# A change to a kernel

A Trainium2 kernel in raw Bass. Each change is traced through the code before it is run; then its result is given, and at the end why.

## The inputs

From the reference program:

~~~python
kernel_name = 'mk_gps_d1_gnn_r8_08c565'
~~~

The reference program's inputs, by name, type and shape:

~~~text
x: float32 [6250, 256]
src: int32 [100000]
dst: int32 [100000]
edge_attr_64: float32 [100000, 64]
node_vec1: float32 [6250, 1]
L0_gnn_W_self: float32 [256, 256]
L0_gnn_W_func: float32 [256, 256]
L0_gnn_W_att: float32 [1, 576]
L0_mix_Wq: float32 [256, 256]
L0_mix_bq: float32 [256]
L0_mix_Wk: float32 [256, 256]
L0_mix_bk: float32 [256]
L0_mix_Wv: float32 [256, 256]
L0_mix_bv: float32 [256]
L0_mix_Wo: float32 [256, 256]
L0_mix_bo: float32 [256]
L0_mix_W1: float32 [256, 1024]
L0_mix_b1: float32 [1024]
L0_mix_W2: float32 [1024, 256]
L0_mix_b2: float32 [256]
L0_mix_ln1_g: float32 [256]
L0_mix_ln1_b: float32 [256]
L0_mix_ln2_g: float32 [256]
L0_mix_ln2_b: float32 [256]
L0_ffn_router_w1: float32 [256, 128]
L0_ffn_router_b1: float32 [128]
L0_ffn_router_w2: float32 [128, 6]
L0_ffn_router_b2: float32 [6]
L0_ffn_expert_w1: float32 [6, 256, 256]
L0_ffn_expert_b1: float32 [6, 256]
L0_ffn_expert_w2: float32 [6, 256, 256]
L0_ffn_expert_b2: float32 [6, 256]
L0_ffn_expert_w3: float32 [6, 256, 256]
L0_ffn_expert_b3: float32 [6, 256]
~~~

## The kernel

This version passes the check below. Parts that the changes do not touch are left out, as marked.

~~~python
from contextlib import ExitStack
import concourse.bass as bass
from concourse import mybir
F32 = mybir.dt.float32
I32 = mybir.dt.int32
U32 = mybir.dt.uint32
BF16 = mybir.dt.bfloat16
F32R = mybir.dt.float32r
ALU = mybir.AluOpType
ACT = mybir.ActivationFunctionType
AX = mybir.AxisListType
N, D = 6250, 256
E, ED = 100000, 64
R = 125
GROUP = 2 * R
GROUPS = N // GROUP
BLOCKS = N // R
LISTS = E // R
KEYS = 8
STEPS = 850
QS, CS = 85, 10
JH = CS // 2
LROW = CS * R
RUN = 17
# ... lines 25 to 35 stand in the diff
EXPERTS = 6
PART = 3
ZS = STEPS // GROUPS
AHEAD = 10
STOCK = 8
APART = 1e3
# ... lines 42 to 49 left out
PRODUCTS = [("blocks", 0, 0), ("blocks", 0, 1)] + [(kind, g, j) for i in range(1, GROUPS + 1) for kind, g, j in
            [("func", i - 1, 0), ("func", i - 1, 1), ("kv", i - 1, 0), ("kv", i - 1, 1)]
            + ([("index", i - 8, 0)] if 8 <= i < 12 else [])] + [("spread", k, h) for k in range(PART) for h in range(2)]
SLOT = {p: n for n, p in enumerate(PRODUCTS)}
READ_BY = {"func": "scored", "kv": "p1_phi", "index": "a_done", "blocks": "spread"}
# ... lines 55 to 63 left out
T = 128
# ... lines 65 to 71 left out
TILES = tuple((2 * GROUP * n + EXPERTS * (T - 1)) // T for n in PARTS)
# ... lines 73 to 75 left out
PART_OF = [k for k, n in enumerate(PARTS) for _ in range(n)]
TPART = [k for k, n in enumerate(TILES) for _ in range(n)]
# ... lines 78 to 88 left out
def freed(eng, sem, count):
    if not (isinstance(count, int) and count <= 0):
        eng.wait_ge(sem, count)
def repeated(eng, n, body, first=0, peeled=1):
    for i in range(first, first + peeled):
        body(i)
    with eng.Fori(first + peeled, n) as i:
        body(i)
def build(nc, x, src, dst, attr, wselfT, wfuncT, wfunc, att_nodes, att_edge, wq, wk, wv, wo, w1, w2,
# ... lines 98 to 100 left out
    with ctx:
        def sb(name, shape, dt=F32, stack=ctx):
            return stack.enter_context(nc.sbuf_tensor(name, shape, dt))
        sems = {}
        def s(name):
            if name not in sems:
                sems[name] = ctx.enter_context(nc.semaphore(name))
            return sems[name]
        xn_rows = nc.dram_tensor("xn_rows", (N, D), F32).ap()
        xnT_d = nc.dram_tensor("xnT_d", (GROUPS, 128, 2 * GROUP), F32).ap()
# ... lines 111 to 120 left out
        sorted_d = [nc.dram_tensor(f"sorted_d{p}", (n * (GROUPS - 1) * 128, D), F32).ap() for p, n in enumerate(FILLS)]
        y_d = [nc.dram_tensor(f"y_d{p}", (T * n, D), F32).ap() for p, n in enumerate(TILES)]
# ... lines 123 to 125 left out
        ident = sb("ident", [128, 128])
# ... lines 127 to 141 left out
        b1_c = sb("b1_c", [128, FC])
# ... lines 143 to 178 left out
        before = sb("before", [TABLES, 1])
        gates = sb("gates", [RUNS, TABLES + 2 + 3, RUN])
# ... lines 181 to 194 left out
        xn_in, xnT_in = w(0, [R, 2, D]), w(1, [128, 2, GROUP])
        f_self = w(1, [R, 2, D])
        n_x = [w(4 + k, [R, 2, D]) for k in range(LN)]
        n_xT = [w(k, [128, 2, GROUP]) for k in (2, 3, 0, 1)]
# ... lines 199 to 208 left out
        m_q, m_e, m_r, m_n = w(2, [128, 2, GROUP]), w(3, [128, 2, GROUP]), w(4, [128, 2, GROUP]), w(5, [128, 2, GROUP])
        m_z, m_y, m_yb, m_yT = w(6, [R, 2, D]), w(7, [R, 2, D]), w(8, [R, 2, D]), w(9, [128, 2, GROUP])
        m_h = w(10, [128, FC, GROUP], 4)
        m_z2, m_o = w(14, [R, 2, D]), w(15, [R, 2, D])
        c_x1, c_xT = [w(8, [R, 2, D]), w(9, [R, 2, D])], [w(10, [128, 2, GROUP]), w(11, [128, 2, GROUP])]
        c_rh = [w(12, [128, 2 * GROUP])[:, k * GROUP:(k + 1) * GROUP] for k in range(2)]
# ... lines 215 to 262 left out
        wo_s = sb("wo_s", [128, 2, D], stack=place)
        w1_s = sb("w1_s", [128, 2, FF], stack=place)
        w2_s = sb("w2_s", [128, FC, D], stack=place)
        kvbd = sb("kvbd", [128, 2, 128], stack=place)
        ksbd = sb("ksbd", [128, 2, 128], stack=place)
# ... lines 268 to 289 left out
        bank = [ctx.enter_context(nc.psum_tensor(f"bank{i}", [128, 512], F32)) for i in range(8)]
        def pt(b):
            return bank[b][:, 0:2 * GROUP].rearrange("p (c n) -> p c n", c=2)
        def pr_(b):
            return bank[b][0:R, :].rearrange("p (j n) -> p j n", j=2)
        def ph(b):
            return bank[b][:, :].rearrange("p (c n) -> p c n", c=2)
# ... lines 297 to 304 left out
            b = blocks_of_part(p - 1)
            z, m = k - TILE0[p] - BACK, TILES[p] - BACK
            return [] if z < 0 else [b[a] for a in range(z * len(b) // m, (z + 1) * len(b) // m)]
        def last_blocks():
            return blocks_of_part(len(PARTS) - 1)
        assert all(TILES[p] - BACK >= 2 * PARTS[p - 1] for p in range(1, len(PARTS)))
# ... lines 311 to 320 stand in the diff
        def _(sp):
            def load(sem, dst_, src_):
                sp.dma_start(dst_, src_).then_inc(s(sem), 16)
            def load_rows(sem, dst_, src_):
                for a, b in ((0, SPLIT), (SPLIT, R)):
                    sp.dma_start(dst_[a:b], src_[a:b]).then_inc(s(sem), 16)
            with nc.allow_non_contiguous_dma(reason="one index of each pair of edge tiles"):
# ... lines 328 to 362 left out
            def mix_weights(k):
                if k < 6:
                    load("w2_in", rv[:, k, :], rowvecs[k:k + 1, :].to_broadcast([R, D]))
                else:
                    to, src_ = ((wq_s[:], cols(wq)), (wo_s[:], cols(wo)), (w1_s[:], cols(w1)), (w2_s[:], cols(w2)),
                                (bv_bc[:], bkv[:, D:2 * D].to_broadcast([128, D])), (bq_c[:], bq), (b1_c[:], b1),
# ... lines 369 to 402 left out
            def relative_in(k):
                freed(sp, s("k_pe"), scored(k - 1, "s2"))
# ... lines 405 to 419 left out
            sp.wait_ge(s("kv_done"), 1)
# ... lines 421 to 436 left out
            fill_v = [t.rearrange("(g a p) d -> g p a d", a=FILLS[p], p=128) for p, t in enumerate(sorted_d)]
# ... lines 438 to 445 left out
            for i in range(GROUPS):
# ... lines 447 to 455 left out
                if i < GROUPS - 1:
                    run_in(2 * i + 3)
                    relative_in(2 * i + 3)
                    for p, n in enumerate(FILLS):
# ... lines 460 to 466 left out
            sp.wait_ge(s("m_q"), GROUPS)
# ... lines 468 to 515 left out
        def _(pool):
# ... lines 517 to 524 left out
            own.did(pool.memset(ident[:], 0.0))
            own.did(pool.memset(bmask[:], 1.0))
            own.settle()
            pool.affine_select(out=ident[:], in_=ident[:], compare_op=ALU.not_equal, fill=1.0, base=0,
# ... lines 529 to 590 left out
        def _(pe):
            def mm(o, l, r, first, last_, **kw):
                return pe.matmul(o, l, r, start=first, stop=last_, **kw)
            pe.wait_ge(s("tab_v"), 1)
            pe.wait_ge(s("consts"), 4)
            for c in range(CS):
                for k in range(KEYS):
                    last = mm(bank[1][0:QS, c:c + 1], below[:, k, c::CS], ones_p[0:LISTS // KEYS, 0:1], k == 0, k == KEYS - 1)
            last.then_inc(s("tab_ps"), 1)
            pe.wait_ge(s("w_in"), 16 * LOADS_EARLY)
            for c in range(2):
                for o in range(2):
                    last = mm(bank[0][:, 2 * c:2 * c + 2], wfunc_s[:, o, c * 128:(c + 1) * 128],
# ... lines 604 to 609 left out
            def its_bank(kind, g, j):
                return bank[ROTATION[SLOT[kind, g, j] % len(ROTATION)]]
            def bank_read(kind, g, j):
                n = SLOT[kind, g, j] - len(ROTATION)
                if n >= 0:
                    was, g0, j0 = PRODUCTS[n]
                    pe.wait_ge(s(READ_BY[was]), g0 + 1 if was == "index" else 2 * g0 + j0 + 1)
            def transposes(g):
                pe.wait_ge(s("normed"), g + 1)
                freed(pe, s("columns"), g)
                for c in range(2):
                    for j in range(2):
                        last = pe.transpose(pt(2)[:, c, j * R:(j + 1) * R], n_x[g % LN][:, j, c * 128:(c + 1) * 128],
                                            ident[0:R, 0:R])
                last.then_inc(s("turned"), 1)
            def func(g, j):
                pe.wait_ge(s("columns"), g + 1)
                bank_read("func", g, j)
                for c in range(2):
                    last = mm(its_bank("func", g, j)[0:R, 0:D + 2], n_xT[g % XB][:, c, j * R:(j + 1) * R], wfuncT_s[:, c, :],
                              c == 0, c == 1)
                last.then_inc(s("func"), 1)
            def kv_part(g, j):
                bank_read("kv", g, j)
                to = its_bank("kv", g, j)
                for c in range(2):
                    mm(to[0:R, :], n_xT[g % XB][:, c, j * R:(j + 1) * R], wkv_s[:, c, :], c == 0, False,
                       skip_group_check=True)
                last = mm(to[0:R, 0:D], ones_p[0:PART, 0:R], bk_p[:, PART, :], False, True, skip_group_check=True)
                last.then_inc(s("p1_kv"), 1)
            def kv_sum(g, j):
                pe.wait_ge(s("p1_phi"), 2 * g + j + 1)
                pe.wait_ge(s("p1_v"), 2 * g + j + 1)
                for c in range(2):
                    last = mm(bank[7][:, c * 129:(c + 1) * 129], p_phi[g % PB][:, j, c * 128:(c + 1) * 128],
                              p_v[g % PB][j][:, c, :], False, False, skip_group_check=True)
                last.then_inc(s("p1_sum"), 1)
            def index_columns(a):
                pe.wait_ge(s("l_done"), a // 2 + 1)
                bank_read("index", a, 0)
                for j in range(JH):
                    k = JH * (a % 2) + j
                    last = pe.transpose(its_bank("index", a, 0)[0:R, j * QS:(j + 1) * QS], (src_f, rel_l)[a // 2][:, k * R:(k + 1) * R],
                                        ident[0:QS, 0:QS])
                last.then_inc(s("a_ps"), 1)
            pe.wait_ge(s("v_ones"), 2 * PB + FB + 3)
            mm(bank[7][:, 0:258], zeros[:, 0:128], zeros[:, 0:258], True, False, skip_group_check=True)
            for i in range(GROUPS + 3):
# ... lines 658 to 666 left out
                if i == GROUPS + 2:
                    pe.wait_ge(s("scored"), 2 * GROUPS)
                    pe.transpose(bank[2][0:BLOCKS, 0:R], sc[:], ident[0:R, 0:R]).then_inc(s("look_ps"), 1)
# ... lines 670 to 672 left out
                if i == 0:
                    pe.wait_ge(s("tab_v"), 5)
                    for c in range(CS):
                        last = pe.transpose(its_bank("blocks", 0, c // JH)[0:BLOCKS, c % JH * QS:(c % JH + 1) * QS], blocks_oh[:, c, :],
                                            ident[0:QS, 0:QS])
                    last.then_inc(s("tab_ps"), 1)
            mm(bank[7][:, 0:258], zeros[:, 0:128], zeros[:, 0:258], False, True,
               skip_group_check=True).then_inc(s("kv_done"), 1)
            pe.wait_ge(s("spread"), 2)
            pe.wait_ge(s("s2_parts"), PART)
            for k in range(PART):
                for h in range(2):
                    bank_read("spread", k, h)
                    last = mm(its_bank("spread", k, h)[0:R, 0:JH * QS], s2_b[:, k, 0:R], spread[:, h * JH * QS:(h + 1) * JH * QS],
# ... lines 687 to 690 left out
            def queries(g):
                pe.wait_ge(s("m_xnT"), 16 * (g + 1))
                freed(pe, s("l_self"), g)
                for o in range(2):
                    for c in range(2):
                        last = mm(pt(0)[:, o, :], wq_s[:, c, o * 128:(o + 1) * 128], xnT_in[:, c, :], c == 0, c == 1)
                last.then_inc(s("m_q"), 1)
            def self_part(g):
                pe.wait_ge(s("m_qread"), 2 * (g + 1))
                pe.wait_ge(s("m_min"), 2 * (g + 1))
                for j in range(2):
                    for c in range(2):
                        last = mm(pr_(0)[:, j, :], xnT_in[:, c, j * R:(j + 1) * R], wself_s[:, c, :], c == 0, c == 1)
# ... lines 704 to 715 stand in the diff
                for j in range(2):
                    for c in range(2):
                        last = mm(pr_(1)[:, j, :], m_e[:, c, j * R:(j + 1) * R], wo_s[:, c, :], c == 0, c == 1)
# ... lines 719 to 735 stand in the diff
                    pe.wait_ge(s("m_hread"), g * 8 + 8)
                if j == 0 and h == 0:
                    freed(pe, s("m_z2"), g)
                for f in range(h * FC // 2, (h + 1) * FC // 2):
                    last = mm(pr_(7)[:, j, :], m_h[:, f, j * R:(j + 1) * R], w2_s[:, f, :], f == 0, f == FC - 1)
                if h == 1:
                    last.then_inc(s("m_d"), 1)
            def look_up(k):
                pe.wait_ge(s("k_dve"), scored(k, "oh"))
                for z in range(RUN):
                    q, c = divmod(RUN * k + z, CS)
                    last = mm(k_look[:, PART * z:PART * (z + 1)], rel_oh[0:R, z * R:z * R + 128], s2_p[:, c * QS + q, :], True, True)
                last.then_inc(s("k_pe"), 1)
            def turn_scores(k):
                pe.wait_ge(s("k_dve"), scored(k, "u1"))
                pe.transpose(k_turn, k_u[:], ident[0:R, 0:R]).then_inc(s("k_pe"), 1)
            def ends(k):
                pe.wait_ge(s("k_dve"), scored(k, "sb"))
                mm(k_ends[:, 0:RUN], k_b[:, 0:1], ident[0:RUN, 0:RUN], True, True)
                mm(k_ends[:, RUN:2 * RUN], k_b[:, R - 1:R], ident[0:RUN, 0:RUN], True, True).then_inc(s("k_pe"), 1)
            def carried(k):
                pe.wait_ge(s("k_dve"), scored(k, "row"))
                mm(k_col, k_rows[0:1, 0, :], ones_row[:, 0:1], True, True)
                mm(k_moved, ones_row[:, 0:R], k_rows[0:1, 2, :], True, True).then_inc(s("k_pe"), 1)
            def turn_back(k):
# ... lines 761 to 779 stand in the diff
                freed(pe, s("summed"), n - 1)
                mm(bank[3 + n % 2][0:R, 0:D + 1], onehot[:, n % AHEAD, :], ring[:, n % RING, 0:D + 1], True, True).then_inc(s("stepped"), 1)
            def steps(i, z0, z1):
                for z in range(z0, z1):
                    step(i * ZS + z)
            def body(i, more=True):
                steps(i, 0, 1)
                if more:
                    queries(i + 1)
# ... lines 789 to 792 left out
                if more:
                    attention(i + 1)
# ... lines 795 to 804 left out
                steps(i, 18, 20)
                down(i, 1, 0)
                steps(i, 20, 22)
                down(i, 1, 1)
                steps(i, 22, 30)
                if more:
# ... lines 811 to 820 stand in the diff
            for n in range(-LEAD, 0):
                scores(n)
            for i in range(GROUPS):
                body(i, i < GROUPS - 1)
            def residual(g):
                k = g % CBUF
# ... lines 827 to 829 left out
                mm(to, ident[0:R, 0:R], c_xn[k], True, False)
                pe.wait_ge(s("c_have"), 2 * g + 2)
                mm(to, ident[0:R, 0:R], c_self[k], False, True).then_inc(s("c_gnn"), 1)
            def norm_turn(g):
                pe.wait_ge(s("normed"), GROUPS + 2 * (g + 1))
                freed(pe, s("c_xT"), g)
                for c in range(2):
                    for j in range(2):
                        last = pe.transpose(pt(1)[:, c, j * R:(j + 1) * R],
                                            accv[:, 2 * g + j, c * 128:(c + 1) * 128], ident[0:R, 0:R])
                last.then_inc(s("c_T1"), 1)
            def router(g):
                pe.wait_ge(s("c_xT"), g + 1)
                freed(pe, s("c_lg"), g - 1)
                for c in range(2):
                    last = mm(bank[3 + 4 * (g % 2)][:, 0:GROUP], rw1_s[:, c, :], c_xT[g % 2][:, c, :], c == 0, c == 1)
                last.then_inc(s("c_rh_ps"), 1)
            def logits(g):
                pe.wait_ge(s("c_rh"), g + 1)
                for j in range(2):
                    last = mm(bank[3 + 4 * (g % 2)][0:R, 256 + 8 * j:256 + 8 * j + EXPERTS],
                              c_rh[g % 2][:, j * R:(j + 1) * R], rw2_s[:], True, True)
                last.then_inc(s("c_lg_ps"), 1)
            def ranks(p):
# ... lines 854 to 856 left out
                to = bank[RANKS_IN[p]]
                mm(to[0:R, 280:280 + n], tri, r_m[:, 0:n], True, False)
                mm(to[0:R, 280:280 + n], ones, r_cum[:, 0:n], False, True)
                mm(to[0:R, 272:272 + EXPERTS], ones, r_e[:, 0, :], True, True).then_inc(s("r_ps"), 1)
# ... lines 861 to 873 left out
            def choose(k):
                p = TPART[k]
                if p not in experts:
                    pe.wait_ge(s("slots"), p + 1)
                    _, experts[p] = nc.values_load_multi_w_load_instructions(
                        te_i[:, p * EPACK:(p + 1) * EPACK], engines=[mybir.EngineType.PE], min_val=0, max_val=(1 << 24) - 1,
                        skip_runtime_bounds_check_because="seven counts of five comparisons each, packed by route_slots")
                z = k - TILE0[p]
                return bass.ds(((experts[p][z % EPACK] >> (3 * (z // EPACK))) & 7).with_bounds(min_val=0, max_val=EXPERTS - 1), 1)
            def tile_turn(k):
                pe.wait_ge(s(f"third_in{k % 3}"), 16 * (2 * AIN[k % 3] + k // 3 + 1))
                freed(pe, s("g_xT"), k)
                for c in range(2):
                    for j in range(JT):
                        last = pe.transpose(ph(0)[:, c, j * 128:(j + 1) * 128], g_x[k % 3][:, j, c * 128:(c + 1) * 128],
                                            ident[:])
                last.then_inc(s("g_T"), 1)
            def layer1(k):
# ... lines 892 to 894 left out
                for o in range(2):
                    for c in range(2):
                        last = mm(ph(2 + k % 2)[:, o, 0:T], g_w1[k % 2][:, c, o * 128:(o + 1) * 128],
                                  g_xT[k % 2][:, c, 0:T], c == 0, c == 1)
                last.then_inc(s("g_h1"), 1)
            def layer2(k):
# ... lines 901 to 903 left out
                for o in range(2):
                    for c in range(2):
                        last = mm(ph(4 + k % 2)[:, o, 0:T], g_w2[k % 2][:, c, o * 128:(o + 1) * 128],
                                  g_h1[k % 2][:, c, 0:T], c == 0, c == 1)
                last.then_inc(s("g_h2"), 1)
            def layer3(k):
# ... lines 910 to 912 left out
                for j in range(JT):
                    for c in range(2):
                        last = mm(ph(6 + k % 2)[:, j, :], g_h2[k % 2][:, c, j * 128:(j + 1) * 128],
# ... lines 916 to 934 left out
        def _(act):
            def ln_rstd(g, var_ready, ln_done, rstd_done, v, l, r):
                act.wait_ge(s(var_ready), 2 * g + 2)
                act.activation(l[:], v[:, :, 1], ACT.Ln, bias=eps_c[:]).then_inc(s(ln_done), 1)
# ... lines 939 to 941 left out
            def n_rstd(g):
                m, l, r = (mv, lnv, rstd) if g % 2 == 0 else (mv2, lnv2, rstd2)
                act.wait_ge(s("var"), 2 * g + 2)
                act.activation(l[:], m[:, :, 1], ACT.Ln, bias=eps_c[:]).then_inc(s("ln"), 1)
# ... lines 946 to 948 left out
            def n_columns(g):
# ... lines 950 to 952 left out
                act.activation(n_xT[g % XB], pt(2), ACT.Copy).then_inc(s("columns"), 1)
            def func_copy(g, j):
# ... lines 955 to 957 left out
                of = bank[ROTATION[SLOT["func", g, j] % len(ROTATION)]]
                act.activation(f_s[g % FB][:, j, 0:D], of[0:R, 0:D], ACT.Copy).then_inc(s("f_done"), 1)
                act.activation(f_s[g % FB][:, j, D + 1:D + 2], of[0:R, D:D + 1], ACT.Copy).then_inc(s("f_done"), 1)
                act.activation(sc[:, 2 * g + j:2 * g + j + 1], of[0:R, D + 1:D + 2], ACT.Copy).then_inc(s("scored"), 1)
# ... lines 962 to 965 left out
            def kv_parts(g, j):
                act.wait_ge(s("p1_kv"), 2 * g + j + 1)
                kv = bank[ROTATION[SLOT["kv", g, j] % len(ROTATION)]][0:R, :]
# ... lines 969 to 971 left out
                act.activation(p_v[g % PB][j][:, :, 0:128], kv[:, D:2 * D].rearrange("p (c n) -> p c n", c=2),
                               ACT.Copy).then_inc(s("p1_v"), 1)
                act.wait_ge(s("p1_exp"), 4 * g + 2 * j + 1)
                act.activation(kv[:, 0:D], kv[:, 0:D], ACT.Relu).then_inc(s("p1_exp"), 1)
            act.wait_ge(s("v_ones"), 2 * PB + FB + 3)
            for i in range(GROUPS + 3):
# ... lines 978 to 987 left out
                if i == 1:
                    act.wait_ge(s("tab_ps"), 3)
                    for h in range(2):
                        act.activation(spread[:, h * JH * QS:(h + 1) * JH * QS],
                                       bank[ROTATION[SLOT["blocks", 0, h]]][0:BLOCKS, 0:JH * QS], ACT.Copy).then_inc(s("spread"), 1)
            act.wait_ge(s("look_ps"), 2)
            for k in range(PART):
                for h in range(2):
                    act.activation(s2_p[:, h * JH * QS:(h + 1) * JH * QS, k],
                                   bank[ROTATION[SLOT["spread", k, h] % len(ROTATION)]][0:R, 0:JH * QS],
                                   ACT.Copy).then_inc(s("s2_spread"), 1)
            def m_queries(g):
                act.wait_ge(s("m_min"), 2 * (g + 1))
                freed(act, s("m_o_ps"), g)
                act.activation(m_e, m_q, ACT.Exp).then_inc(s("m_exp"), 1)
                freed(act, s("m_phi"), g)
                for o in range(2):
                    act.activation(m_r[:, o], pt(0)[:, o], ACT.Relu, bias=bq_c[:, o:o + 1]).then_inc(s("m_qread"), 1)
            def m_norm(g):
                ln_rstd(GROUPS + g, "var", "ln", "rstd", mv, lnv, rstd)
# ... lines 1008 to 1018 stand in the diff
            def distances(n):
                freed(act, s("stepped"), n - AHEAD + 1)
                act.activation(onehot[:, n % AHEAD, :], iota_r[:], ACT.Abs, bias=a_rel_v[:, n:n + 1], scale=-1.0).then_inc(s("far"), 1)
            def shares(n):
                k, z = divmod(n, RUN)
                if z == 0:
                    act.wait_ge(s("k_dve"), scored(k, "ap"))
                act.wait_ge(s("far"), n + 1)
                one = onehot[:, n % AHEAD, :]
                act.activation(one, one, ACT.Exp, bias=a_p[:, k % 2, z:z + 1], scale=-APART).then_inc(s("onehot"), 1)
            def rescale(k):
                act.wait_ge(s("k_dve"), scored(k, "cm"))
# ... lines 1031 to 1039 stand in the diff
                    distances(n + STOCK + 1)
                if 0 <= n + STOCK < STEPS:
                    shares(n + STOCK)
            def selections(i, z0, z1):
                for z in range(z0, z1):
                    select(i * ZS + z)
# ... lines 1046 to 1064 left out
            def self_copy(i):
                act.wait_ge(s("l_self_ps"), i + 1)
                freed(act, s("self_out"), 32 * i)
                act.activation(l_self, pr_(0), ACT.Copy).then_inc(s("l_self"), 1)
# ... lines 1069 to 1071 left out
            def clear(a, b):
                return act.activation(acc[:, a:b], zeros[0:R, 0:1].to_broadcast([R, b - a]), ACT.Copy).then_inc(s("cleared"), 1)
            m_norm(0)
            act.wait_ge(s("kv_done"), 1)
# ... lines 1076 to 1082 left out
            for n in range(-LEAD, 0):
# ... lines 1084 to 1086 left out
            def have_self(g):
# ... lines 1088 to 1090 left out
                for j in range(2):
                    act.activation(c_self[k][:, j], c_self[k][:, j], ACT.Copy,
                                   scale=have[:, 2 * g + j:2 * g + j + 1]).then_inc(s("c_have"), 1)
            def row_rstd(g):
                act.wait_ge(s("var"), 4 * GROUPS + 2 * g + 2)
                act.activation(lnv_b[:, 2 * g:2 * g + 2], mv_b[:, 2 * g:2 * g + 2, 1], ACT.Ln, bias=eps_c[:]).then_inc(s("ln"), 1)
# ... lines 1097 to 1099 left out
            def norm_copy(g):
                act.wait_ge(s("c_T1"), g + 1)
                freed(act, s("c_rh_ps"), g - 1)
                act.activation(c_xT[g % 2], pt(1), ACT.Copy).then_inc(s("c_xT"), 1)
            def router_relu(g):
                act.wait_ge(s("c_rh_ps"), g + 1)
                freed(act, s("c_lg_ps"), g - 1)
                act.activation(c_rh[g % 2], bank[3 + 4 * (g % 2)][:, 0:GROUP], ACT.Relu,
                               bias=rb1_c[:]).then_inc(s("c_rh"), 1)
# ... lines 1109 to 1130 left out
            def turned(k):
                act.wait_ge(s("g_T"), k + 1)
                freed(act, s("g_h1"), k - 1)
                act.activation(g_xT[k % 2][:, :, 0:T], ph(0)[:, :, 0:T], ACT.Copy).then_inc(s("g_xT"), 1)
            def relu1(k):
# ... lines 1136 to 1138 left out
                for o in range(2):
                    ins = act.activation(g_h1[k % 2][:, o, 0:T], ph(2 + k % 2)[:, o, 0:T], ACT.Relu,
                                         bias=eb_c[:, 0, e, o:o + 1].rearrange("p a b -> p (a b)"))
                ins.then_inc(s("g_relu1"), 1)
            def relu2(k):
# ... lines 1144 to 1146 left out
                for o in range(2):
                    ins = act.activation(g_h2[k % 2][:, o, 0:T], ph(4 + k % 2)[:, o, 0:T], ACT.Relu,
                                         bias=eb_c[:, 1, e, o:o + 1].rearrange("p a b -> p (a b)"))
                ins.then_inc(s("g_relu2"), 1)
            chosen = {}
            def act_expert(k):
                p = TPART[k]
                if p not in chosen:
                    act.wait_ge(s("slots"), p + 1)
                    _, chosen[p] = nc.values_load_multi_w_load_instructions(
                        te_i[:, p * EPACK:(p + 1) * EPACK], engines=[mybir.EngineType.Activation], min_val=0, max_val=(1 << 24) - 1,
                        skip_runtime_bounds_check_because="seven counts of five comparisons each, packed by route_slots")
# ... lines 1159 to 1173 left out
        def _(v):
# ... lines 1175 to 1186 left out
            def p1_norm(g):
# ... lines 1188 to 1190 left out
                for j in range(2):
                    ins = v.tensor_scalar(n_x[g % LN][:, j], n_x[g % LN][:, j], m[:, j, 0:1], r[:, j:j + 1], ALU.subtract,
                                          ALU.mult)
# ... lines 1194 to 1196 left out
            t.did(v.tensor_scalar(keys[:, 0, :], dlast[:], -float((R - 1) // 2), 1.0 / R, ALU.add, ALU.mult))
# ... lines 1198 to 1210 left out
            t.did(v.tensor_scalar(tabs[:, 1, :], bank[1][0:QS, 0:CS], float(LISTS - 1), None, ALU.min))
# ... lines 1212 to 1216 left out
            t.did(v.tensor_scalar(tabs[:, 4, :], tabs[:, 2, :], float(R), None, ALU.mult))
# ... lines 1218 to 1221 left out
            v.tensor_copy(wfuncT_s[:, :, D:D + 2], bank[0][:, 0:4].rearrange("p (c k) -> p c k", c=2)).then_inc(s("tab_v"), 1)
# ... lines 1223 to 1243 left out
            def p1_edges(c):
                h = c % ATTRS
                v.wait_ge(s(f"third_in{h}"), 32 * (c // ATTRS + 1))
                v.tensor_tensor(attr_s[:, h], attr_s[:, h], awe[:, None, :].to_broadcast([R, CHUNK, ED]),
                                ALU.mult).then_inc(s("attr_mul"), 1)
# ... lines 1249 to 1251 left out
            def kv_phi(g):
                for j in range(2):
                    v.wait_ge(s("p1_exp"), 4 * g + 2 * j + 2)
                    freed(v, s("p1_sum"), 2 * (g - PB) + j + 1)
                    v.scalar_tensor_tensor(p_phi[g % PB][:, j], p_exp[:, j], 1.0, bank[ROTATION[SLOT["kv", g, j] % len(ROTATION)]][0:R, 0:D], ALU.min,
# ... lines 1257 to 1270 left out
            def index_columns(a):
# ... lines 1272 to 1274 left out
                v.tensor_copy(to[:, :, j0:j0 + JH].rearrange("p q j -> p j q"),
                              bank[ROTATION[SLOT["index", a, 0] % len(ROTATION)]][0:R, 0:JH * QS].rearrange("p (j q) -> p j q", q=QS)).then_inc(s("a_done"), 1)
            def segment_starts():
# ... lines 1278 to 1280 left out
                t.did(v.tensor_scalar(reset[:, 1:LROW], reset[:, 1:LROW], -BIG, None, ALU.mult))
# ... lines 1282 to 1289 left out
            def carry_gates():
                v.wait_ge(s("pre_in"), 32)
                first, end, lst, rel, end0, lst0 = (gates[:, k, :] for k in range(TABLES + 2))
                run_on, carry, where = (gates[:, TABLES + 2 + k, :] for k in range(3))
                t.did(v.tensor_tensor(carry, first, end0, ALU.is_equal))
                t.did(v.tensor_tensor(run_on, lst, lst0, ALU.not_equal))
                t.settle()
                t.did(v.tensor_tensor(carry, carry, run_on, ALU.mult))
                t.did(v.tensor_tensor(first, first, end, ALU.is_equal))
                t.settle()
                t.did(v.tensor_tensor(first, first, carry, ALU.mult))
                t.did(v.scalar_tensor_tensor(where, rel, 1.0, carry, ALU.add, ALU.mult))
                t.settle()
                v.tensor_scalar(where, where, -1.0, None, ALU.add).then_inc(s("gates"), 1)
                v.tensor_scalar(carry, carry, BIG, -BIG, ALU.mult, ALU.add).then_inc(s("gates"), 1)
                v.tensor_scalar(run_on, first, BIG, -BIG, ALU.mult, ALU.add).then_inc(s("gates"), 1)
            def pack_blocks():
# ... lines 1307 to 1312 left out
                t.did(v.scalar_tensor_tensor(to, each[:, :, PACK:2 * PACK], 64.0, each[:, :, 0:PACK], ALU.mult, ALU.add))
                t.settle()
                t.did(v.scalar_tensor_tensor(to, each[:, :, 2 * PACK:3 * PACK], 4096.0, to, ALU.mult, ALU.add))
                t.settle()
                n = ZS - 3 * PACK
                t.did(v.scalar_tensor_tensor(to[:, :, 0:n], each[:, :, 3 * PACK:ZS], 262144.0, to[:, :, 0:n], ALU.mult, ALU.add))
# ... lines 1319 to 1363 left out
            t.did(v.tensor_copy(s2_c[:, 0, :], bank[2][0:BLOCKS, 0:R]))
# ... lines 1365 to 1368 left out
            v.wait_ge(s("kv_done"), 1)
            v.wait_ge(s("w2_in"), 16 * LOADS_MIX)
            v.wait_ge(s("consts"), CONSTS)
            for c in range(2):
                t.did(v.scalar_tensor_tensor(kvbd[:, c, :], bv_bc[:, c * 128:(c + 1) * 128],
                                             bank[7][:, c * 129 + 128:c * 129 + 129],
                                             bank[7][:, c * 129:c * 129 + 128], ALU.mult, ALU.add))
            t.settle()
            for c in range(2):
                v.tensor_tensor(kvbd[:, c, :], kvbd[:, c, :], bmask[:], ALU.mult).then_inc(s("kvbd"), 1)
                v.tensor_scalar(ksbd[:, c, :], bmask[:], bank[7][:, c * 129 + 128:c * 129 + 129], None,
                                ALU.mult).then_inc(s("kvbd"), 1)
            v.wait_ge(s("w2_in"), 16 * LOADS_MIX)
            for c in range(2):
                v.tensor_tensor(wself_s[:, c, c * 128:(c + 1) * 128], wself_s[:, c, c * 128:(c + 1) * 128], ident[:],
                                ALU.subtract).then_inc(s("wself"), 1)
            def blocks_of(i):
                _, values = nc.values_load_multi_w_load_instructions(
                    blk_pk[:, bass.ds(i * PACK, PACK)], engines=[mybir.EngineType.DVE], min_val=0, max_val=(1 << 24) - 1,
                    skip_runtime_bounds_check_because="four numbers below 64 each, packed by pack_blocks")
# ... lines 1389 to 1396 left out
            def scaled(own, z, mv_, rstd_, j):
                own.did(v.tensor_scalar(z[:, j], z[:, j], mv_[:, j, 0:1], rstd_[:, j:j + 1], ALU.subtract, ALU.mult))
            def by_row(z, to, k, op):
                return v.tensor_tensor(to, z, rv[:, k:k + 1, :].to_broadcast([R, 2, D]), op)
            def m_clip(g):
                v.wait_ge(s("m_q"), g + 1)
                freed(v, s("m_exp"), g)
                for o in range(2):
                    v.tensor_scalar(m_q[:, o], pt(0)[:, o], bq_c[:, o:o + 1], 0.0, ALU.add,
                                    ALU.min).then_inc(s("m_min"), 1)
            def m_sum(g):
# ... lines 1408 to 1410 left out
                v.tensor_tensor(m_n, m_e, m_r, ALU.add).then_inc(s("m_phi"), 1)
            def m_den(g):
                own = Own(v, s("ma_own"), 3, g)
                v.wait_ge(s("m_nd"), g + 1)
                own.did(v.tensor_scalar(m_q, pt(1), 1e-6, None, ALU.add))
                return own
            def m_inverse(own, o):
                if o == 0:
                    own.settle()
                own.did(v.reciprocal(m_q[:, o], m_q[:, o]))
            def m_quotient(own, g):
# ... lines 1422 to 1428 stand in the diff
                m_inverse(own, 1)
                m_quotient(own, g)
            def m_biased(g):
                v.wait_ge(s("m_xn"), 32 * (g + 1))
                freed(v, s("m_T"), g)
                by_row(xn_in, m_z, 0, ALU.add).then_inc(s("m_xb"), 1)
            def m_residual(g):
                v.wait_ge(s("m_xb"), g + 1)
                v.wait_ge(s("m_o_ps"), g + 1)
                v.tensor_tensor(m_z, pr_(1), m_z, ALU.add).then_inc(s("m_z"), 1)
            def m_spread(g, own, j):
                v.wait_ge(s("m_z"), g + 1)
                spread_of(own, m_z, st, j)
            def m_scaled(g, own, j):
                v.wait_ge(s("rstd"), GROUPS + g + 1)
                scaled(own, m_z, mv, rstd, j)
            def m_gained(own):
                own.settle()
                own.did(by_row(m_z, m_z, 1, ALU.mult))
            def m_normed(own):
                own.settle()
                own.end()
                by_row(m_z, m_y, 2, ALU.add).then_inc(s("m_y"), 1)
# ... lines 1452 to 1460 left out
            def m_keep(g):
                v.wait_ge(s("m_y"), g + 1)
                freed(v, s("m_z2"), g)
                by_row(m_y, m_yb, 3, ALU.add).then_inc(s("m_yb"), 1)
# ... lines 1465 to 1475 left out
            def m_gained2(own):
                own.settle()
                own.did(by_row(m_z2, m_z2, 4, ALU.mult))
# ... lines 1479 to 1485 left out
            def m_last(g, own):
                v.wait_ge(s("m_affine"), g + 1)
                own.settle()
                own.end()
                v.tensor_tensor(m_o, m_o, m_x, ALU.add).then_inc(s("m_out"), 1)
            def second_half(g):
# ... lines 1492 to 1499 stand in the diff
            m_affine(0)
            m_keep(0)
            v.memset(zrow, 0.0).then_inc(s("zrow"), 1)
            def one_hot(k):
                v.wait_ge(s("rel_in"), 16 * (k + 1))
                v.tensor_scalar(rel_oh[:], rel_oh[:], iota_p[:], None, ALU.is_equal).then_inc(s("k_dve"), 1)
            def of_target(k):
                v.wait_ge(s("k_pe"), scored(k, "s2"))
                v.tensor_reduce(k_u[:], k_look[0:R].rearrange("p (z k) -> p z k", k=PART), AX.X, ALU.add).then_inc(s("k_dve"), 1)
            def of_source(k):
                v.wait_ge(s("k_dve"), scored(k, "u0"))
                v.wait_ge(s(f"rows_in{k % 3}"), 16 * RUN * (k // 3 + 1))
                v.tensor_tensor(k_u[:], k_u[:], ring[:, RUN * (k % 3):RUN * (k % 3 + 1), D + 1], ALU.add).then_inc(s("k_dve"), 1)
            def of_edge(k):
                v.wait_ge(s("k_pe"), scored(k, "ut"))
                v.wait_ge(s(f"run_in{k % 2}"), 64 * (k // 2 + 1))
                v.tensor_tensor(k_e[:], k_turn, rowt[:, k % 2, 1, 0:R], ALU.add).then_inc(s("k_dve"), 1)
            def leaky(k):
                v.wait_ge(s("k_dve"), scored(k, "t"))
                v.scalar_tensor_tensor(k_e[:], k_e[:], 0.01, k_e[:], ALU.mult, ALU.max).then_inc(s("k_dve"), 1)
            def forward(k):
                v.wait_ge(s("k_dve"), scored(k, "le"))
                v.tensor_tensor_scan(k_f[:], rowt[:, k % 2, 0, 0:R], k_e[:], -BIG, ALU.add, ALU.max).then_inc(s("k_dve"), 1)
            def backward(k):
                v.wait_ge(s("k_dve"), scored(k, "sf"))
                v.tensor_tensor_scan(k_b[:, ::-1], rowt[:, k % 2, 0, R:0:-1], k_f[:, ::-1], -BIG, ALU.add, ALU.max).then_inc(s("k_dve"), 1)
            def running(k):
                v.wait_ge(s("k_pe"), scored(k, "fl"))
                here, was = k_m[:, k % 2, :], k_m[:, (k + 1) % 2, :]
                if k:
                    v.tensor_copy(here[:, 0:1], was[:, RUN:RUN + 1]).then_inc(s("k_dve"), 1)
                else:
                    v.memset(here[:, 0:1], -BIG).then_inc(s("k_dve"), 1)
                v.tensor_tensor_scan(here[:, 1:], ctab[:, k % 2, 0, :], k_ends[:, RUN:2 * RUN], was[:, RUN:RUN + 1] if k else -BIG,
                                     ALU.add, ALU.max).then_inc(s("k_dve"), 1)
            def carries(k):
                v.wait_ge(s("k_dve"), scored(k, "run"))
                was = k_m[:, k % 2, 0:RUN]
                v.tensor_tensor(k_rows[:, 0, :], was, ctab[:, k % 2, 1, :], ALU.add).then_inc(s("k_dve"), 1)
                v.tensor_tensor(k_rows[:, 1, :], k_ends[:, 0:RUN], was, ALU.max).then_inc(s("k_dve"), 1)
                v.wait_ge(s("k_dve"), scored(k, "max"))
                v.tensor_tensor(k_rows[:, 2, :], k_rows[:, 1, :], was, ALU.subtract).then_inc(s("k_dve"), 1)
            def moved(k):
                v.wait_ge(s("k_pe"), scored(k, "col"))
                v.tensor_copy(k_mi[:], k_col).then_inc(s("k_dve"), 1)
                freed(v, s("k_corr"), k)
                v.scalar_tensor_tensor(k_cm[:], frel[:, k % 2, :], iota_p[0:R], k_moved, ALU.is_equal, ALU.mult).then_inc(s("k_dve"), 1)
            def whole_max(k):
                v.wait_ge(s("k_dve"), scored(k, "mi"))
                v.tensor_tensor_scan(k_f[:], rowt[:, k % 2, 0, 0:R], k_b[:], k_mi[:], ALU.add, ALU.max).then_inc(s("k_dve"), 1)
            def below_max(k):
                v.wait_ge(s("k_dve"), scored(k, "f2"))
                v.tensor_tensor(k_e[:], k_e[:], k_f[:], ALU.subtract).then_inc(s("k_dve"), 1)
            def kept(k):
                v.wait_ge(s("k_pe"), scored(k, "pt"))
# ... lines 1555 to 1587 stand in the diff
                    k, y = divmod(n, RUN)
                    scores(n)
                    if y == 0:
                        v.wait_ge(s("k_corr"), k + 1)
                    v.wait_ge(s("stepped"), n + 1)
                    freed(v, s("summed"), n)
                    to = accv[:, bass.ds(at[z], 1), :].rearrange("p b n -> p (b n)")
                    v.scalar_tensor_tensor(to, to, corr[:, k % 2, y:y + 1], bank[3 + n % 2][0:R, 0:D + 1], ALU.mult,
# ... lines 1596 to 1677 left out
            for n in range(-LEAD, 0):
# ... lines 1679 to 1699 left out
            def rows(g):
# ... lines 1701 to 1704 left out
                for j in range(2):
                    v.scalar_tensor_tensor(c_x1[k][:, j], accv[:, 2 * g + j, 0:D], rden[:, 2 * g + j:2 * g + j + 1],
                                           pr_(2 + 2 * k)[:, j], ALU.mult, ALU.add).then_inc(s("c_r"), 1)
# ... lines 1708 to 1717 left out
            def norm(g):
                k = g % 2
                v.wait_ge(s("rstd"), 2 * GROUPS + g + 1)
                for j in range(2):
                    b = 2 * g + j
                    v.tensor_scalar(accv[:, b, 0:D], c_x1[k][:, j], mv_b[:, b, 0:1], rstd_b[:, b:b + 1], ALU.subtract,
                                    ALU.mult).then_inc(s("normed"), 1)
            def keep_logits(g):
# ... lines 1726 to 1728 left out
                v.tensor_tensor(lg_b[:, 2 * g:2 * g + 2, :],
                                bank[3 + 4 * (g % 2)][0:R, 256:272].rearrange("p (j n) -> p j n", j=2)[:, :, 0:EXPERTS],
# ... lines 1731 to 1739 left out
            def row(p, k):
# ... lines 1741 to 1743 left out
            def route_scores(p):
                v.wait_ge(s("c_lg"), GROUP0[p] + PARTS[p])
                o.did(v.tensor_reduce(row(p, 0), blocks_in(p, lg_b), AX.X, ALU.max))
                o.settle()
                v.tensor_tensor(wide(p, r_pr), blocks_in(p, lg_b), along(p, 0), ALU.subtract).then_inc(s("r_dve"), 1)
            def route_shares(p):
                pr = wide(p, r_pr)
                v.wait_ge(s("r_act"), 2 * p + 1)
                o.did(v.tensor_reduce(row(p, 1), pr, AX.X, ALU.add))
                o.settle()
                o.did(v.reciprocal(row(p, 1), row(p, 1)))
                o.settle()
                o.did(v.tensor_tensor(pr, pr, along(p, 1), ALU.mult))
                o.settle()
            def route_best(p, k):
                oh, pr = wide(p, r_oh[k]), wide(p, r_pr)
                o.did(v.tensor_reduce(row(p, k), pr, AX.X, ALU.max))
                o.settle()
                o.did(v.tensor_tensor(oh, pr, along(p, k), ALU.is_equal))
                o.settle()
                o.did(v.tensor_tensor(oh, oh, each(p, six), ALU.mult))
                o.settle()
                o.did(v.tensor_reduce(row(p, 2), oh, AX.X, ALU.min))
                o.settle()
                o.did(v.tensor_tensor(oh, each(p, six), along(p, 2), ALU.is_equal))
# ... lines 1769 to 1772 left out
                else:
                    v.tensor_tensor(row(p, 3), row(p, 1), row(p, 0), ALU.subtract).then_inc(s("r_dve"), 1)
# ... lines 1775 to 1912 left out
def lay_out(i):
# ... lines 1914 to 1916 left out
    col = lambda b: c(b.reshape(-1, 128).T)
# ... lines 1918 to 1942 left out
~~~

## The check

Each version is built for the chip and then run in the instruction-level simulator with its race detector on. The run must end, and the outputs must be finite and agree with the reference within bounds. A version can fail by a data race, a semaphore race, a deadlock, NaN or inf, wrong values, a read of memory that it has not written, or a refusal by the build. The simulator fills memory that was never written with NaN and refuses most reads of bytes that still belong to an earlier tile.

## Change 1, to the kernel above

~~~diff
--- before.py
+++ after.py
@@ -25,11 +25,15 @@
 RUNS = STEPS // RUN
 RING = 3 * RUN
 ROW = D + 2
-LEAD = 24
+LEAD = 31
 RIN = [(RUNS + 2 - k) // 3 for k in range(3)] + [0]
 TABLES = 4
-BY_DVE = ("oh", "u0", "u1", "t", "le", "sf", "sb", "start", "run", "min", "max", "row", "mi", "cm", "f2", "p", "ap")
-BY_PE = ("s2", "ut", "fl", "col", "pt")
+BY_DVE = dict(oh=0, u0=3, u1=3, t=6, le=6, sf=7, sb=8, start=11, run=11, min=12, max=12, row=12, mi=15, cm=15, f2=16, p=17, ap=20)
+BY_PE = dict(s2=2, ut=5, fl=10, col=14, pt=19)
+CORR = 18
+ORDER = {by: {w: n + 1 for n, w in enumerate(sorted(((k, what) for k in range(RUNS) for what in at),
+                                                    key=lambda w: (RUN * w[0] + at[w[1]], first * w[0], list(at).index(w[1]))))}
+         for by, at, first in (("dve", BY_DVE, 1), ("pe", BY_PE, -1))}
 FF = 1024
 FC = FF // 128
 HEAD = 32
@@ -311,10 +315,10 @@
         block = ctx.enter_context(nc.Block())
         LOADS_EARLY, LOADS_MIX, LOADS_LATE, CONSTS = 7, 20, 3 * EXPERTS, 14
         def scored(k, what):
-            return k * (17 if what in BY_DVE else 5) + (BY_DVE.index(what) if what in BY_DVE else BY_PE.index(what)) + 1
-        def stage_of(n):
-            return divmod(n + LEAD, RUN)
-        chain = bank[6]
+            return ORDER["dve" if what in BY_DVE else "pe"][k, what] if k >= 0 else 0
+        def runs_at(n):
+            return [(k, n + LEAD - RUN * k) for k in range(max(0, (n + LEAD) // RUN - 1), min(RUNS, (n + LEAD) // RUN + 1))]
+        chain = bank[2]
         k_look, k_far, k_moved = chain[:, 0:PART * RUN], chain[0:R, 64:64 + RUN], chain[0:R, 96:96 + RUN]
         k_turn, k_ends, k_col = chain[0:RUN, 128:128 + R], chain[0:1, 256:256 + 2 * RUN], chain[0:RUN, 300:301]
         @block.sync
@@ -704,12 +708,9 @@
                 last.then_inc(s("l_self_ps"), 1)
             def attention(g):
                 pe.wait_ge(s("m_phi"), g + 1)
-                freed(pe, s("m_z"), g)
                 freed(pe, s("m_yT"), g)
                 for o in range(2):
-                    mm(pt(1)[:, o, :], ksbd[:, o, :], m_n[:, o, :], True, True)
-                for o in range(2):
-                    last = mm(pt(2)[:, o, :], kvbd[:, o, :], m_n[:, o, :], True, True)
+                    last = mm(pt(1)[:, o, :], ksbd[:, o, :], m_n[:, o, :], True, True)
                 last.then_inc(s("m_nd"), 1)
             def project(g):
                 pe.wait_ge(s("m_att"), g + 1)
@@ -719,17 +720,16 @@
                 last.then_inc(s("m_o_ps"), 1)
             def turn(g):
                 pe.wait_ge(s("m_y"), g + 1)
-                freed(pe, s("m_yT"), g)
                 for c in range(2):
                     for j in range(2):
-                        last = pe.transpose(pt(2)[:, c, j * R:(j + 1) * R], m_y[:, j, c * 128:(c + 1) * 128],
+                        last = pe.transpose(pt(1)[:, c, j * R:(j + 1) * R], m_y[:, j, c * 128:(c + 1) * 128],
                                             ident[0:R, 0:R])
                 last.then_inc(s("m_T"), 1)
             def hidden(g, f):
                 pe.wait_ge(s("m_yT"), g + 1)
-                freed(pe, s("m_hread"), g * 8 + f)
+                freed(pe, s("m_hread"), g * 8 + f - 1)
                 for c in range(2):
-                    last = mm(bank[5][:, 0:GROUP], w1_s[:, c, f * 128:(f + 1) * 128], m_yT[:, c, :], c == 0, c == 1)
+                    last = mm(bank[5 + f % 2][:, 0:GROUP], w1_s[:, c, f * 128:(f + 1) * 128], m_yT[:, c, :], c == 0, c == 1)
                 last.then_inc(s("m_h"), 1)
             def down(g, j, h):
                 if h == 0:
@@ -761,19 +761,10 @@
                 pe.wait_ge(s("k_dve"), scored(k, "p"))
                 pe.transpose(k_far, k_e[:], ident[0:RUN, 0:RUN]).then_inc(s("k_pe"), 1)
             def scores(n):
-                k, at = stage_of(n)
-                if k >= RUNS:
-                    return
-                if at == 1:
-                    look_up(k)
-                if at == 3:
-                    turn_scores(k)
-                if at == 7:
-                    ends(k)
-                if at == 10:
-                    carried(k)
-                if at == 14:
-                    turn_back(k)
+                for k, at in reversed(runs_at(n)):
+                    for what, do in (("s2", look_up), ("ut", turn_scores), ("fl", ends), ("col", carried), ("pt", turn_back)):
+                        if at == BY_PE[what]:
+                            do(k)
             def step(n):
                 scores(n)
                 pe.wait_ge(s("onehot"), n + 1)
@@ -811,10 +802,18 @@
                     turn(i + 1)
                 steps(i, 30, ZS)
             pe.wait_ge(s("w2_in"), 16 * LOADS_MIX)
+            queries(0)
             pe.wait_ge(s("kvbd"), 4)
+            for c in range(2):
+                last = pe.transpose(bank[7][:, c * 128:(c + 1) * 128], kvbd[:, c, :], ident[:])
+            last.then_inc(s("kv_done"), 1)
+            attention(0)
+            pe.wait_ge(s("kvbd"), 5)
+            for c in range(2):
+                last = mm(bank[7][:, c * D:(c + 1) * D], kvbd[:, c, :], wo_s[:, c, :], True, True)
+            last.then_inc(s("kv_done"), 1)
             pe.wait_ge(s("wself"), 2)
-            queries(0)
-            attention(0)
+            pe.wait_ge(s("kvbd"), 6)
             project(0)
             self_part(0)
             turn(0)
@@ -1008,11 +1007,11 @@
             def m_turn(g):
                 act.wait_ge(s("m_T"), g + 1)
                 freed(act, s("m_h"), g * 8)
-                act.activation(m_yT, pt(2), ACT.Copy).then_inc(s("m_yT"), 1)
+                act.activation(m_yT, pt(1), ACT.Copy).then_inc(s("m_yT"), 1)
             def m_hidden(g, f):
                 act.wait_ge(s("m_h"), g * 8 + f + 1)
                 freed(act, s("m_d"), 2 * g)
-                act.activation(m_h[:, f], bank[5][:, 0:GROUP], ACT.Relu, bias=b1_c[:, f:f + 1]).then_inc(s("m_hread"), 1)
+                act.activation(m_h[:, f], bank[5 + f % 2][:, 0:GROUP], ACT.Relu, bias=b1_c[:, f:f + 1]).then_inc(s("m_hread"), 1)
             def m_norm2(g):
                 ln_rstd(g, "m_var2", "m_ln2", "m_rstd2", mv2, lnv2, rstd2)
             a_rel_v = a_rel[:].rearrange("p q c -> p (q c)")
@@ -1031,9 +1030,9 @@
                 freed(act, s("summed"), RUN * (k - 1))
                 act.activation(corr[:, k % 2, :], k_cm[:], ACT.Exp, scale=-1.0).then_inc(s("k_corr"), 1)
             def select(n):
-                k, at = stage_of(n)
-                if k < RUNS and at == 12:
-                    rescale(k)
+                for k, at in runs_at(n):
+                    if at == CORR:
+                        rescale(k)
                 if n == -STOCK:
                     distances(0)
                 if 0 <= n + STOCK and n + STOCK + 1 < STEPS:
@@ -1422,7 +1421,7 @@
                 own.settle()
                 own.end()
                 freed(v, s("m_o_ps"), g)
-                v.tensor_tensor(m_e, pt(2), m_q, ALU.mult).then_inc(s("m_att"), 1)
+                v.tensor_tensor(m_e, m_n, m_q, ALU.mult).then_inc(s("m_att"), 1)
             def m_attention(g):
                 own = m_den(g)
                 m_inverse(own, 0)
@@ -1492,8 +1491,12 @@
                 own = Own(v, s("mc_own"), 6, g)
                 own.k = 2
                 return own
+            v.wait_ge(s("kv_done"), 2)
+            v.tensor_copy(kvbd[:], bank[7][:, 0:2 * 128].rearrange("p (c n) -> p c n", c=2)).then_inc(s("kvbd"), 1)
             m_clip(0)
             m_sum(0)
+            v.wait_ge(s("kv_done"), 3)
+            v.tensor_copy(wo_s[:], bank[7][:, :].rearrange("p (c n) -> p c n", c=2)).then_inc(s("kvbd"), 1)
             m_attention(0)
             m_biased(0)
             m_residual(0)
@@ -1555,33 +1558,31 @@
                 freed(v, s("onehot"), RUN * (k - 1))
                 v.tensor_scalar(a_p[:, k % 2, :], k_far, LEAST, None, ALU.max).then_inc(s("k_dve"), 1)
             def scores(n):
-                k, at = stage_of(n)
-                if k >= RUNS:
-                    return
-                if at == 0:
-                    one_hot(k)
-                if at == 2:
-                    of_target(k)
-                    of_source(k)
-                if at == 4:
-                    of_edge(k)
-                    leaky(k)
-                if at == 5:
-                    forward(k)
-                if at == 6:
-                    backward(k)
-                if at == 8:
-                    running(k)
-                if at == 9:
-                    carries(k)
-                if at == 11:
-                    moved(k)
-                if at == 12:
-                    whole_max(k)
-                if at == 13:
-                    below_max(k)
-                if at == 15:
-                    kept(k)
+                for k, at in runs_at(n):
+                    if at == BY_DVE["oh"]:
+                        one_hot(k)
+                    if at == BY_DVE["u0"]:
+                        of_target(k)
+                        of_source(k)
+                    if at == BY_DVE["t"]:
+                        of_edge(k)
+                        leaky(k)
+                    if at == BY_DVE["sf"]:
+                        forward(k)
+                    if at == BY_DVE["sb"]:
+                        backward(k)
+                    if at == BY_DVE["run"]:
+                        running(k)
+                    if at == BY_DVE["row"]:
+                        carries(k)
+                    if at == BY_DVE["mi"]:
+                        moved(k)
+                    if at == BY_DVE["f2"]:
+                        whole_max(k)
+                    if at == BY_DVE["p"]:
+                        below_max(k)
+                    if at == BY_DVE["ap"]:
+                        kept(k)
             def steps(i, at, z0, z1):
                 for z in range(z0, z1):
                     n = i * ZS + z
~~~

### Trace

1. Hunks in order.
- LEAD goes 24→31. BY_DVE and BY_PE become stage maps, CORR=18, and ORDER numbers the increments of `k_dve` and `k_pe`.
- `scored` reads ORDER; `runs_at` replaces `stage_of`; `chain` moves from bank 6 to bank 2.
- `attention` loses the pt(2) product and the `m_z` wait. `turn` goes to bank 1 and loses its `m_yT` wait. `hidden` alternates banks 5 and 6.
- PE `scores` loops over two runs.
- Prologue: `queries(0)` is earlier, kvbd is transposed in bank 7, and wo_s is replaced through bank 7. `kv_done` reaches 3 and `kvbd` reaches 6.
- ACT: `m_turn`, `m_hidden` and `select` follow. DVE: `m_e = m_n * m_q`, two copies, and a new `scores`.

2. ORDER. DVE keys are (17k+at, k, index). Ties: p(k) at 17k+17 with oh(k+1), p first; ap(k) at 17k+20 with u0 and u1 of k+1, ap first. DVE `scores` walks k upward, so issue matches. Inside a run the pairs t/le, start/run, min/max/row and mi/cm are issued in dict order. PE ties: pt(k) and s2(k+1) both at 17k+19; key -k puts s2(k+1) first, and `reversed(runs_at(n))` issues it first. Counts agree.

3. Coverage by `runs_at`. At n=-31 it gives range(0,1), at=0. At n=-14 it gives k=0 at 17 and k=1 at 0. At n=400, 431//17=25 gives k=24 at 23 and k=25 at 6. At n=849, 880//17=51 gives range(50,50), empty; run 49 reached at=20 at n=822. Lower runs see at 17..33, which includes 20. Every stage fires once. `scored(-1, "s2")` is 0, and `freed` skips it.

4. Does overlap of runs collide in bank 2? look_up(k+1) waits for oh(k+1), which follows mi(k), cm(k) and p(k) on DVE, so earlier chain reads are complete. It and turn_back(k) then write. DVE's next chain read is kept(k), waiting for pt(k), numbered after s2(k+1). turn_scores(k+1) waits for u1(k+1), after both kept(k) and of_target(k+1). ends waits for sb, carried for row, and running and moved wait for fl and col. Accesses alternate; all chain products start fresh, so cleared written-bits lose no sum.

5. Scratch. k_e is written by below_max(k) and read by turn_back(k). of_edge(k+1) rewrites it after ut(k+1), which follows pt(k). k_f is read by below_max at 17 and rewritten at 24. k_rows is rewritten after fl(k+1), past col(k). k_cm is protected by `freed(v, s("k_corr"), k)`.

6. Cycles through steps? Each PE stage waits on DVE two stages back (5←3, 10←8, 14←12, 19←17, 2←0). Each DVE stage that waits on PE waits one back (3←2, 6←5, 11←10, 15←14, 20←19). PE step n waits `summed` n-1, that is, DVE step n-2. ACT shares(17k) comes at select 17k-8, and ap(k) at DVE 17k-11. rescale(k) at 17k-13 waits `summed` 17k-17. kept waits `onehot` 17k-17, produced by select 17k-26. distances in select 17k-8 waits `stepped` 17k-8, whose onehot comes from select 17k-17. No cycle. Ring: of_source(k) runs at n=17k-28, while step 17k-35 was the last user of those slots, seven steps before.

7. Loads. relative_in(2i+3) waits for s2(2i+2) at n=34i+5, and one_hot(2i+3) needs it at 34i+20. Run 2i+2 is now wanted at 34i+3 instead of 34i+10; its load stands in left-out lines and cannot be decided here.

8. Bank 1 without the `m_z` wait. attention(g) waits `m_yT` g, set when ACT finished reading turn(g-1). turn(g-1) waited for m_y, which follows m_residual(g-1)'s read of pr_(1). So m_z is implied. project(g) waits m_att, which comes after m_den read pt(1). turn(g) waits m_y g+1. attention(g) already held the wait that turn lost.

9. Banks 5/6. f=0 and f=1 of group 0 have counts -1 and 0, so no wait. f=2 waits for 1, the read of f=0. g=1, f=0 waits for 7, the read of f=6, same bank. ACT uses `5 + f % 2` too. The chain has left bank 6. Bank 2 was freed by s2_c's read, behind `s2_parts`, which PE waits for. Tail products in bank 2 come after steps whose onehot required ap.

10. Algebra. The old form was (kvbdᵀn / den)ᵀ wo. ksbd is the block mask scaled per row, so den is constant inside a head, and kvbd is masked to the same blocks. Division therefore commutes, giving (n/den)ᵀ(kvbd·wo). PE computes lhsT.T @ rhs with lhsT = kvbdᵀ, which is kvbd·wo. Right per chunk c, and 2·256 fp32 columns fill bank 7 exactly.

11. Prologue order. PE waits `kvbd` 4 (DVE's bank 7 reads done), transposes, and `kv_done` becomes 2. DVE copies and `kvbd` becomes 5. DVE then runs m_clip(0) and m_sum(0), which need queries(0), issued before. attention(0) needs m_phi, available. PE waits 5, multiplies, and `kv_done` becomes 3. DVE copies wo_s (its PE read finished) and `kvbd` becomes 6, before project(0). Each semaphore has one in-order incrementing engine. down's bank 7 writes come after `kvbd` 6. The copies are 4-byte PSUM reads to SBUF on VectorE, which is legal.

12. m_n is now read by m_quotient on DVE. The write reaches it through m_phi → m_nd. m_e keeps `freed(v, s("m_o_ps"), g)`.

13. queries(0) no longer waits for `kvbd` before writing bank 0. Could ACT still be reading a spread product there? look_up reads s2_p on PE with no printed `s2_spread` wait. One may stand in left-out lines 687–690, just before `def queries`; the printed lines do not settle it. m_xnT and w2_in are still waited for. wself is waited for before self_part.

14. Forecast: the printed waits close. The riskiest new access is the two-run sharing of bank 2, closed by look_up's `pe.wait_ge(s("k_dve"), scored(k, "oh"))` together with kept's wait for pt. What remains is the unprinted load schedule against LEAD=31 and bank 0 at the earlier queries(0). A pass is expected.

Verdict before the run: it passes the check (chance of passing: 77 in 100).

### Result

The version passed the check. It also gave the right result on a Trainium2 chip.

## Why change 1 passed

A near version failed with a data race:

~~~text
PsumBankConflict: PSUM bank conflict (core 0): PE WRITE(bank2) and the earlier DVE READ(bank2) both use PSUM bank 2, partitions 0-31, and nothing orders them: the earlier instruction is DVE instruction #401 and engine PE is only synchronized with DVE instructions through #400.
Prior Instruction I-29167 : DVE TensorScalarPtr wait:S[k_pe]>=5 out=[dt.float32@a_p_set:[[34, 125], [1, 17]]] in=[dt.float32@bank2_set+64:[[512, 125], [1, 17]], -30000] op0=AluOpType.max reverse0=False op1=AluOpType.bypass reverse1=False apply_transpose=False is_tensor_scalar_addr=False is_scalar_tensor_tensor=False is_tensor_tensor_scan=False negate_second_output=False  update:S[k_dve]++1
[cut]
~~~

From that version to this one:

~~~diff
--- before.py
+++ after.py
@@ -33,6 +33,6 @@
 CORR = 18
 ORDER = {by: {w: n + 1 for n, w in enumerate(sorted(((k, what) for k in range(RUNS) for what in at),
-                                                    key=lambda w: (RUN * w[0] + at[w[1]], w[0], list(at).index(w[1]))))}
-         for by, at in (("dve", BY_DVE), ("pe", BY_PE))}
+                                                    key=lambda w: (RUN * w[0] + at[w[1]], first * w[0], list(at).index(w[1]))))}
+         for by, at, first in (("dve", BY_DVE, 1), ("pe", BY_PE, -1))}
 FF = 1024
 FC = FF // 128
@@ -762,5 +762,5 @@
                 pe.transpose(k_far, k_e[:], ident[0:RUN, 0:RUN]).then_inc(s("k_pe"), 1)
             def scores(n):
-                for k, at in runs_at(n):
+                for k, at in reversed(runs_at(n)):
                     for what, do in (("s2", look_up), ("ut", turn_scores), ("fl", ends), ("col", carried), ("pt", turn_back)):
                         if at == BY_PE[what]:
~~~

The fragile place is the tie at 17k+19, where `pt` of run k and `s2` of run k+1 fall in the same step, and both write the chain in bank 2. `look_up(k+1)` waits only for `oh` of run k+1, which DVE issues before `kept(k)`. That wait says nothing about `kept(k)` having read `k_far`.

The near version walked runs upward, so `turn_back(k)` came first. With that numbering `pt` of run 0 is count 5. The message's DVE read, `wait:S[k_pe]>=5` with output `a_p_set`, is therefore `kept(0)`. The PE write is likely `look_up(1)`, free to land during that read; PE was synchronized only through DVE #400, and the read is #401.

Here `reversed(runs_at(n))` issues `look_up(k+1)` first, and `first * w[0]` with -1 for PE numbers it first. `kept(k)` now waits for the later `pt`, so both writes are complete. The next PE write to bank 2, `turn_scores(k+1)`, waits for `u1`, which DVE issues after `kept(k)`.

The deciding rule is in the message and in the Trainium skill's PSUM page: two engines may not touch one bank in the same partitions unordered, even at different columns.

The trace in hindsight. The forecast was right. Step 4 decided it, with step 2 supplying the tie order: `s2` of k+1 comes before `pt` of k, and `kept(k)` waits for the later count. Two doubts rested on left-out lines: the load schedule against LEAD=31 in step 7, and bank 0 at the earlier `queries(0)` in step 13. The pass shows neither fails under the checker, and the chip gave the right result; the unseen lines that order them remain unnamed. Step 9 also leaned partly on the increments of `s2_parts`, which are not printed; PE's wait for them, `pe.wait_ge(s("s2_parts"), PART)`, is.

To carry over. When stages of successive runs start to overlap in one PSUM bank, take each step where two runs tie and check that the other engine's read waits for the last write issued there, and that the next write waits for that read. Check that issue order and semaphore numbering change together.
